# A change to a kernel

A Trainium2 kernel in raw Bass. Each change is traced through the code before it is run; then its result is given, and at the end why.

## The inputs

The reference program's inputs, by name, type and shape:

~~~text
L0_attn_x: float32 [4, 1024, 256]
L0_attn_Wq: float32 [256, 256]
L0_attn_Wk: float32 [256, 256]
L0_attn_Wv: float32 [256, 256]
L0_attn_Wf1: float32 [256, 32]
L0_attn_Wf2: float32 [32, 256]
L0_attn_Wbeta: float32 [256, 8]
L0_attn_Wog1: float32 [256, 32]
L0_attn_Wog2: float32 [32, 256]
L0_attn_norm_w: float32 [256]
L0_attn_Wo: float32 [256, 256]
L0_ffn_w1: float32 [8, 1024, 256]
L0_ffn_w2: float32 [8, 256, 512]
L0_ffn_router_w: float32 [8, 256]
~~~

## The kernel

This version passes the check below. Parts that the changes do not touch are left out, as marked.

~~~python
import numpy as np
from contextlib import ExitStack
from dataclasses import dataclass
import concourse.bass as bass
from concourse import mybir
F32 = mybir.dt.float32
I32 = mybir.dt.int32
U32 = mybir.dt.uint32
ALU = mybir.AluOpType
ACT = mybir.ActivationFunctionType
AX = mybir.AxisListType
P = 128
BATCH, SEQ, DIM = 4, 1024, 256
TOKENS = BATCH * SEQ
KCH = DIM // P
EXPERTS, INNER, TOPK = 8, 512, 2
# ... lines 17 to 19 left out
SLOTS = TOKENS * TOPK // P + EXPERTS - 1
# ... lines 21 to 30 left out
GROUPS = 4
GT = TOKENS // P // GROUPS
LEAD, CHOSEN = 2, GROUPS - 1
HEADS, HD = 8, 32
HQ = P // HD
CHAINS = (HEADS // HQ) * BATCH
RANK = 32
# ... lines 38 to 41 left out
PT = CT * UN
# ... lines 43 to 46 left out
LOW, PAIR = 3, 2
# ... lines 48 to 52 left out
FG = 2 * RANK + HEADS
# ... lines 54 to 116 left out
class Routing(Counting):
    def __init__(self, table, lasting, sb, sem, banks, rw, ident, rows, slot_u):
        super().__init__(lasting, sem("r_own"))
        self.rw, self.ident, self.lower = rw, ident, lasting["lower"]
# ... lines 121 to 124 left out
        self.prob, self.rank, self.both, self.slot, self.pick = (
            sb(n, [P, GT, EXPERTS]) for n in ("prob", "rank", "both", "slot", "pick"))
# ... lines 127 to 131 left out
        (self.s_stat, self.s_var, self.s_ln, self.s_std, self.s_xn, self.s_tr, self.s_xt, self.s_gate, self.s_sub, self.s_exp,
         self.s_both, self.s_cnt, self.s_rows) = (
            sem("r_" + n) for n in "stat var ln std xn tr xt gate sub exp both cnt rows".split())
# ... lines 135 to 191 left out
    def rank_vector(self, dve, g):
# ... lines 193 to 205 left out
        dve.tensor_scalar(r.both[:, :, :], r.rank[:, :, :], float(TOPK), None, ALU.is_lt).then_inc(r.s_both, 1)
# ... lines 207 to 235 left out
        before = r.p_c[g][0].rearrange("p (i e) -> p i e", e=EXPERTS)
# ... lines 237 to 252 left out
    def std_scalar(self, act, g):
# ... lines 254 to 256 left out
        act.activation(self.rstd[:, :], self.rstd[:, :], ACT.Exp, scale=-0.5).then_inc(self.s_std, 1)
# ... lines 258 to 273 left out
    def gate_tensor(self, pe, g, counts=None):
        r, b = self, g % len(self.rows)
        def gate(i):
            n = GT * g + i
            pe.wait_ge(r.s_xt, n + 1)
            if i == 0 and g > 1:
                pe.wait_ge(r.s_sub, g - 1)
            for k in range(KCH):
                t = pe.matmul(r.p_g[g][:, i * EXPERTS:(i + 1) * EXPERTS], r.xt[n % 2][:, k, :], r.rw[:, k, :], start=(k == 0), stop=(k == KCH - 1))
            t.then_inc(r.s_gate, 1)
        for i in range(GT):
# ... lines 285 to 288 left out
            for k in range(KCH):
                t = pe.transpose(r.p_t[n % 2][:, k * P:(k + 1) * P], r.rows[b][:, i, k * P:(k + 1) * P], r.ident[:, :])
            t.then_inc(r.s_tr, 1)
            if i > 0:
                gate(i - 1)
            if i == GT // 2 and counts is not None:
                r.count_tensor(pe, counts)
        gate(GT - 1)
    def late_turn_tensor(self, pe, g, q):
# ... lines 298 to 300 left out
        for i in range(2):
            for k in range(KCH):
                t = pe.transpose(r.late[:, i * DIM + k * P:i * DIM + (k + 1) * P], r.rows[b][:, 2 * q + i, k * P:(k + 1) * P], r.ident[:, :])
# ... lines 304 to 310 left out
    def late_gate_tensor(self, pe, g, q):
        r, n = self, GT * g + 2 * q
        pe.wait_ge(r.s_xt, n + 2)
        for i in range(2):
            for k in range(KCH):
                t = pe.matmul(r.p_g[g][:, (2 * q + i) * EXPERTS:(2 * q + i + 1) * EXPERTS], r.xt[i][:, k, :], r.rw[:, k, :], start=(k == 0), stop=(k == KCH - 1))
            t.then_inc(r.s_gate, 1)
    def count_tensor(self, pe, g):
# ... lines 319 to 322 left out
        flat = r.both[:, :, :].rearrange("p i e -> p (i e)")
# ... lines 324 to 329 left out
class Table:
    def __init__(self, sb, sem, groups):
        self.full = (groups * (TOKENS // GROUPS) * TOPK - EXPERTS * (P - 1)) // (2 * P) * 2
# ... lines 333 to 389 left out
    def rest_entries_vector(self, dve, r):
# ... lines 391 to 395 left out
        rest = t.tile_f[0:1, t.full:SLOTS]
        link(dve.tensor_scalar(rest, rest, t.used[0:1, 0:1], float(t.full), ALU.add, ALU.subtract))
        dve.tensor_copy(t.tile[:, t.full:SLOTS], rest).then_inc(t.s_tab, 1)
# ... lines 399 to 404 left out
def spare_rows(eng, empty, xs, s):
    for m in range(SPARE_TILES):
        eng.dma_start(xs[XS_SPARE + m * P:XS_SPARE + (m + 1) * P, :], empty[:, :]).then_inc(s, 16)
def ffn_first(nc, tag, x_in, x1, a, xs, pool_sems):
    with ExitStack() as ctx:
# ... lines 410 to 415 left out
        psum = [ctx.enter_context(nc.psum_tensor(f"{tag}_bank{i}", [P, 512], F32)) for i in range(8)]
        consts, lasting = constants(sb, SHARED)
        ident, rw = lasting["ident"], sb("rw", [P, KCH, EXPERTS])
# ... lines 419 to 421 left out
        s_x = [sem(f"x{g}") for g in range(GROUPS)]
        x = [sb(f"x{i}", [P, GT, DIM]) for i in range(GROUPS)]
# ... lines 424 to 427 left out
        r = Routing(table, lasting, sb, sem, (psum[0:2], p_g, p_c), rw, ident, [sb(f"rows{i}", [P, GT, XW]) for i in range(GROUPS)],
                    [sb(f"slot_u{i}", [P, TOPK, GT], U32) for i in range(GROUPS)])
        def first_sync(sp):
            for g in range(GROUPS):
                for b in range(BATCH):
                    sp.dma_start(x[g][:, 2 * b:2 * b + 2, :], x_in[b * SEQ + g * PT:b * SEQ + (g + 1) * PT, :].rearrange("(i p) d -> p i d", p=P)).then_inc(s_x[g], 16)
# ... lines 434 to 436 left out
            for g in range(GROUPS):
                sp.wait_ge(s_x[g], 16 * BATCH)
                for b in range(BATCH):
# ... lines 440 to 443 left out
            sp.wait_ge(s_copy, 16 * BATCH * LEAD)
# ... lines 445 to 448 left out
        def first_vector(dve):
            for g in range(CHOSEN + 1):
                dve.wait_ge(s_x[g], 16 * BATCH)
# ... lines 452 to 480 left out
        def first_gpsimd(pool):
# ... lines 482 to 486 left out
            pool.wait_ge(s_copy, 16 * BATCH * GROUPS)
# ... lines 488 to 490 left out
        late = Late(r, CHOSEN, x[CHOSEN], s_x[CHOSEN], s_cst, 16 * 2, s_init, SPARE_TILES, empty, 16 * TOPK * GT * LEAD,
                    [LEAD, CHOSEN], Slots(None, None, 0, 1, 6, 8, 9, 13))
        experts(nc, sb, sem, psum, a, ident, table, wts, xs, x1, pool_sems, first, late, ahead)
        clear(nc, sems)
def ffn_second(nc, tag, a, table, x2, out, xs, pool_sems):
    with ExitStack() as ctx:
# ... lines 497 to 502 left out
        psum = [ctx.enter_context(nc.psum_tensor(f"{tag}_bank{i}", [P, 512], F32)) for i in range(8)]
        consts, lasting = constants(sb, SHARED)
        ident, rw, s_copy = lasting["ident"], sb("rw", [P, KCH, EXPERTS]), sem("copy")
        s_cst, s_x, s_init = sem("cst"), sem("x"), sem("init")
        x, empty = sb("x", [P, GT, DIM]), sb("empty", [P, XW])
        table.room(sb, sem)
        r = Routing(table, lasting, sb, sem, (psum[0:2], [late_gate(psum)], [late_counts(psum)]), rw, ident,
# ... lines 510 to 514 left out
        def next_sync(sp, load):
# ... lines 516 to 518 left out
            for b in range(BATCH):
                sp.dma_start(x[:, 2 * b:2 * b + 2, :], token_rows(x2, b * SEQ + CHOSEN * PT, PT // P)).then_inc(s_x, 16)
# ... lines 521 to 525 left out
        def first_gpsimd(pool):
            pool.wait_ge(s_cst, 16 * 2)
            table.empty(pool, empty, lasting["part"][:, 0:1])
            pool.wait_ge(s_x, 16 * BATCH)
        def copy_out(sp):
            for g in range(GROUPS):
                rows = slice(g * TOKENS // GROUPS, (g + 1) * TOKENS // GROUPS)
                sp.dma_start(out[rows, :].rearrange("(p i) d -> p (i d)", p=P),
                             x2[rows, :].rearrange("(p i) d -> p (i d)", p=P)).then_inc(s_copy, 16)
            sp.wait_ge(s_copy, 16 * GROUPS)
        wts = Weights(sb, sem)
        first = Front(first_sync, next_sync, None, first_scalar, first_tensor, first_gpsimd)
        late = Late(r, 0, x, s_x, s_cst, 16 * 2, s_init, 0, empty, 16 * TOPK * GT * PASSES,
                    [0], Slots(2, 4, 6, 7, 12, 14, 15, 19))
        ahead = [sb(f"ahead{i}", [P, XW])[:, :] for i in range(AHEAD)]
        experts(nc, sb, sem, psum, a, ident, table, wts, xs, x2, pool_sems, first, late, ahead, copy_out)
# ... lines 542 to 555 left out
class Late:
# ... lines 557 to 559 left out
    s_x: object
# ... lines 561 to 578 left out
class Weights:
    def __init__(self, sb, sem):
        self.w1, self.w2 = sb("w1", [P, EXPERTS * KCH * 2 * INNER]), sb("w2", [P, EXPERTS * ICH * DIM])
        self.s = sem("w")
    def load(self, sp, a, which):
        for e in which:
            if e > 0:
                sp.wait_ge(self.s, 32 * e)
            sp.dma_start(self.w1[:, e * 2048:(e + 1) * 2048].rearrange("p (k f) -> p k f", k=KCH), a["w1t"][e]).then_inc(self.s, 16)
# ... lines 588 to 590 left out
def experts(nc, sb, sem, psum, a, ident, table, wts, xs, total, pool_sems, first_of, late, rows_ahead, finish=None):
    rows = [sb(f"tile{i}", [P, XW]) for i in range(2)]
    ahead = len(rows_ahead)
    rowsT = [sb(f"tileT{i}", [P, KCH * P]) for i in range(2)]
# ... lines 595 to 600 left out
    half_now = [[sb(f"{n}{i}", [P, KCH, INNER]) for i in range(2)] for n in ("gate_now", "up_now")]
# ... lines 602 to 607 left out
    s_xT, s_xTs, s_first, s_place, s_wt = sem("xT"), sem("xTs"), sem("first"), sem("place"), sem("wt")
# ... lines 609 to 615 left out
    def arrived(eng, m, j, b):
        if early(m, ahead - 2):
            eng.wait_ge(s_ahead[m], 16)
        else:
            eng.wait_ge(s_in[b], 16 * j + (16 - 8 * ahead))
    def fetch(eng, copy, m, b, half):
        e = eng.value_load(table.expert[0:1, bass.ds(m, 1)], min_val=0, max_val=EXPERTS - 1)
        eng.wait_ge(wts.s, e * 32 + 32)
        src = w1[:, :].rearrange("p (e k s f) -> p e k s f", e=EXPERTS, k=KCH, s=2)[:, bass.ds(e, 1), :, half, :]
        copy(half_now[half][b][:, :, :], src.rearrange("p e k f -> p (e k) f")).then_inc(s_now[half], 1)
    with nc.Block() as block:
        @block.sync
        def _(sp):
# ... lines 629 to 639 left out
            if first_of.next_sync is not None:
# ... lines 641 to 654 left out
            if finish is not None:
# ... lines 656 to 659 left out
        def _(pe):
            def turn_rows(m, j, b):
# ... lines 662 to 664 left out
                for k in range(KCH):
                    t = pe.transpose(p_x[:, k * P:(k + 1) * P], tile(m, b)[:, k * P:(k + 1) * P], ident[:, :])
                t.then_inc(s_xT, 1)
            def up(m, b, half):
# ... lines 669 to 673 left out
                bank = (p_g if half == 0 else p_u)[b]
                for i in range(ICH):
                    for k in range(KCH):
                        t = pe.matmul(bank[:, i * P:(i + 1) * P],
                                      half_now[half][b][:, k, i * P:(i + 1) * P],
                                      rowsT[b][:, k * P:(k + 1) * P], start=(k == 0), stop=(k == KCH - 1))
# ... lines 680 to 725 left out
        def _(act):
            def route(m):
                if at.moments is not None and m == at.moments + 1:
# ... lines 729 to 737 left out
            def step(m, b, last=False):
# ... lines 739 to 747 left out
                act.activation(inner[b][:, :], p_g[b][:, :], ACT.Silu).then_inc(s_silu, 1)
# ... lines 749 to 764 left out
        def _(dve):
# ... lines 766 to 793 left out
            def route(m):
                if m == at.stats:
                    dve.wait_ge(late.s_x, 16 * BATCH)
                    dve.wait_ge(late.s_cst, late.constants)
                if at.stats is not None and at.stats <= m < at.stats + 2:
# ... lines 799 to 824 left out
            if first_of.vector is not None:
# ... lines 826 to 839 left out
        def _(pool):
            def step(m, j, b):
# ... lines 842 to 845 left out
                pool.indirect_dma_start(total, bass.IndirectOffsetOnAxis(ap=place[b][:, 0:1], axis=0), yout[b][:, :], None,
# ... lines 847 to 866 left out
def attn_constants():
# ... lines 868 to 870 left out
    for g in range(2):
        sel[g * HQ + p // HD, g, p] = -1.0
# ... lines 873 to 875 left out
class Setup:
# ... lines 877 to 879 left out
    vector_end: object
# ... lines 881 to 883 left out
def attn(nc, x1, x2, xs, w, f_scr, table, pool_sems):
    cst = w
    with ExitStack() as ctx:
# ... lines 887 to 889 left out
        psum = [ctx.enter_context(nc.psum_tensor(f"at_bank{i}", [P, 512], F32)) for i in range(2)]
# ... lines 891 to 893 left out
        wq, wk, wv, wo = (last(n, [P, KCH, DIM]) for n in ("wq", "wk", "wv", "wo"))
        nw, rw = last("nw", [P, KCH]), last("rw", [P, KCH, EXPERTS])
        wcat = last("wcat", [P, KCH, FG])
        wrank = last("wrank", [P, DIM])
        consts, lasting = constants(last, sum(CONSTS.values()))
        ident, headsum, headcol = (lasting[n] for n in ("ident", "headsum", "headcol"))
# ... lines 900 to 908 left out
        fg = last("fg", [FG, BATCH * PT])
        kept_rows, kept_slots = last("kept_rows", [P, GT, XW]), last("kept_slots", [P, TOPK, GT], U32)
        xT = gt[:, :, :].rearrange("p (k c) t -> p k (c t)", k=KCH)
        S = last("S", [P, CHAINS, HD])
# ... lines 913 to 915 left out
        s_w, s_const, s_init, s_stat, *s_x = kept
        begin = ctx.enter_context(ExitStack())
        first_rows = {n: begin.enter_context(nc.sbuf_tensor(f"begin_{n}", [P, BATCH * PT // P, DIM], F32)) for n in ("xa", "ya")}
        first_rows["stats"] = begin.enter_context(nc.sbuf_tensor("begin_stats", [P, BATCH * PT // P, 6], F32))
        loads = 16 * 10
        def setup_sync(sp):
            for b in range(BATCH):
                sp.dma_start(first_rows["xa"][:, 2 * b:2 * b + 2, :], token_rows(x1, b * SEQ, PT // P)).then_inc(s_x[b // 2], 16)
            sp.dma_start(consts[:, :], cst["consts"]).then_inc(s_const, 16)
            for dst, src in ((wcat, "wcat"), (wk, "wk"), (rw, "rwt")):
                sp.dma_start(dst[:, :, :], w[src]).then_inc(s_w, 16)
            sp.dma_start(nw[:, :], w["nw"]).then_inc(s_w, 16)
            sp.wait_ge(s_w, loads)
        def setup_scalar(act):
# ... lines 930 to 935 stand in the diff
        def setup_vector(dve):
            dve.memset(epsk[:, :], EPS)
            dve.memset(eps4[:, :], 4 * EPS)
            dve.memset(mask[:, :], 1.0).then_inc(s_init, 1)
            dve.wait_ge(s_init, 1)
            dve.memset(mask[:, :].rearrange("p (u s) -> p u s", s=GS)[:, :, 0:1], 0.0)
            dve.memset(S[:, :, :], 0.0)
            xa, stats = first_rows["xa"], first_rows["stats"]
            for h in range(2):
                dve.wait_ge(s_x[h], 16 * BATCH // 2)
                for i in range(h * BATCH * PT // P // 2, (h + 1) * BATCH * PT // P // 2):
                    dve.bn_stats(stats[:, i, :], xa[:, i, :]).then_inc(s_stat, 1)
            dve.wait_ge(s_stat, BATCH * PT // P)
        def setup_vector_end(dve):
# ... lines 950 to 955 left out
            for c in range(KCH):
                dve.tensor_scalar(wo[:, c, :], wo[:, c, :], nw[:, c:c + 1], None, ALU.mult)
            Routing.start(dve, table, lasting)
        setup = Setup(setup_sync, setup_scalar, setup_vector, setup_vector_end, s_const, s_w, loads)
# ... lines 960 to 968 left out
        def routing(sb, sem, banks):
            return Routing(table, lasting, sb, sem, banks, rw, ident, [kept_rows], [kept_slots])
# ... lines 971 to 974 left out
        def rows(sb, z, b, begins):
            b["o"], b["xr"] = sb("o", [P, CHAINS, PT], at=z), sb("xr", [P, BATCH * PT // P, DIM], at=z)
            if begins:
                b["xa"], b["ya"] = (sb(n, [P, BATCH * PT // P, DIM], at=z) for n in ("xa", "ya"))
                b["stats"] = sb("stats", [P, BATCH * PT // P, 6], at=z)
        def one(tag, s, nxt):
            scope, sb, sem, sems = emission(tag)
            with scope:
                b = fetched(sem)
                decays_and_triangles(nc, sb, sem, psum, s, env, nxt is None)
                with ExitStack() as z:
                    rows(sb, z, b, nxt is not None)
# ... lines 987 to 990 left out
        with scope:
            between(nc, sb, sem, psum, None, 0, env, {"o": None, "xr": None, **first_rows}, routing, setup)
# ... lines 993 to 998 left out
QUARTERS = [(g, c) for g in range(2) for c in range(2)]
BY_TIME = [(g, c) for c in range(2) for g in range(2)]
def both(t, g, c):
    return t[:, g * BATCH + 2 * c:g * BATCH + 2 * c + 2, :].rearrange("p c t -> p (c t)")
def between(nc, sb, sem, psum, prev, nxt, env, z, routing, setup=None):
    (x2, xs, wq, wk, wo, wcat, wrank, ident, headsum, epsk, eps4, k, q, kb, gt, xT, fg, lf, table, pool_sems) = (
        env[n] for n in ("x2 xs wq wk wo wcat wrank ident headsum epsk eps4 k q kb gt xT fg lf table pool_sems").split())
    o, xr, xa, ya, stats = (z[n] for n in ("o", "xr", "xa", "ya", "stats"))
    ends, begins = prev is not None, nxt is not None
    routes = ends and begins
    NT = BATCH * PT // P
# ... lines 1010 to 1013 left out
    with ExitStack() as scope:
# ... lines 1015 to 1021 left out
        s_fg, s_fgc, s_bt, s_beta = sem("fg"), sem("fgc"), sem("bt"), sem("beta")
        s_mm, s_ev, s_lv, s_rv = sem("mm"), sem("ev"), sem("lv"), sem("rv")
# ... lines 1024 to 1030 left out
        with nc.Block() as block:
            @block.sync
            def _(sp):
                stores = 0
                if setup is not None:
                    setup.sync(sp)
                if ends:
                    for b in range(BATCH):
# ... lines 1039 to 1044 left out
            def _(pool):
                if ends:
                    for j, (g, c) in enumerate(BY_TIME):
                        pool.wait_ge(s_y, j + 1)
                        pool.tensor_tensor(sqy[j][:, :], both(o, g, c), both(o, g, c), ALU.mult).then_inc(s_sqy, 1)
                if begins:
                    for j, (g, c) in enumerate(QUARTERS):
                        pool.wait_ge(s_ev, j + 1)
                        pool.tensor_tensor(sqk[j][:, :], both(k, g, c), both(k, g, c), ALU.mult).then_inc(s_sq, 1)
            @block.tensor
            def _(pe):
                def job(j):
                    t, w, g, c = JOBS[j]
                    if j >= 3:
                        pe.wait_ge(s_ev, j - 2)
                    for kc in range(KCH):
                        i = pe.matmul(psum[j % 3][:, :], w[:, kc, g * P:(g + 1) * P], xT[:, kc, c * 512:(c + 1) * 512],
                                      start=(kc == 0), stop=(kc == KCH - 1))
                    i.then_inc(s_mm, 1)
                if setup is not None:
                    pe.wait_ge(setup.s_const, 16)
                for first in (0, 2):
# ... lines 1067 to 1069 left out
                    for i in range(2 * first, 2 * first + 4) if begins else ():
# ... lines 1071 to 1073 left out
                        for c in range(KCH):
                            t = pe.transpose(psum[i % 2][:, c * P:(c + 1) * P], xn[:, i, c * P:(c + 1) * P], ident[:, :])
                        t.then_inc(s_tr, 1)
                if begins:
                    if setup is not None:
                        pe.wait_ge(setup.s_w, setup.loads)
                    for c in range(2):
                        pe.wait_ge(s_xt, NT // 2 * (c + 1))
                        for kc in range(KCH):
                            t = pe.matmul(psum[2 + c][0:FG, :], wcat[:, kc, :], xT[:, kc, c * 512:(c + 1) * 512],
                                          start=(kc == 0), stop=(kc == KCH - 1))
                        t.then_inc(s_fg, 1)
                if ends:
                    for i in range(NT):
# ... lines 1088 to 1092 left out
                        for g in range(2):
                            t = pe.matmul(psum[i % 2][:, 0:DIM], o[:, g * BATCH + b, half * P:(half + 1) * P], wo[:, g, :], start=(g == 0), stop=(g == 1))
                        t.then_inc(s_wo, 1)
                if begins:
                    pe.wait_ge(s_fgc, 2)
                    for j, (g, c) in enumerate(QUARTERS):
                        if ends:
                            pe.wait_ge(s_ly, j + 1)
                        pe.matmul(psum[4 + j][:, :], wrank[0:RANK, g * P:(g + 1) * P], fg[0:RANK, c * 512:(c + 1) * 512],
# ... lines 1102 to 1109 left out
                if begins:
                    for j in range(4, 8):
                        job(j)
                    for j in range(4):
                        pe.wait_ge(s_sq, j + 1)
                        pe.wait_ge(s_ev, min(j + 5, 8))
# ... lines 1116 to 1119 left out
                    for j, (g, c) in enumerate(QUARTERS):
                        pe.wait_ge(s_lf, j + 1)
                        pe.matmul(psum[4 + j][:, :], wrank[2 * RANK:FG, g * P:(g + 1) * P], fg[2 * RANK:FG, c * 512:(c + 1) * 512],
                                  start=True, stop=True).then_inc(s_bb, 1)
            @block.scalar
            def _(act):
                def job(j):
                    t, w, g, c = JOBS[j]
                    act.wait_ge(s_mm, j + 1)
                    act.activation(both(t, g, c), psum[j % 3][:, :], ACT.Silu).then_inc(s_ev, 1)
                def turn(i):
                    act.wait_ge(s_tr, i + 1)
                    act.copy(xT[:, :, i * P:(i + 1) * P], psum[i % 2][:, 0:DIM].rearrange("p (k t) -> p k t", k=KCH)).then_inc(s_xt, 1)
                act.preload_act_table_set("natural_log_exp_and_others")
                if setup is not None:
                    setup.scalar(act)
                if begins:
# ... lines 1137 to 1139 left out
                    act.activation(rstd[:, :], rstd[:, :], ACT.Exp, scale=-0.5).then_inc(s_std, 1)
                def spread(j):
                    act.wait_ge(s_ssy, j + 1)
                    act.activation(ry[j][:, :], psum[4 + j][:, :], ACT.Ln, bias=eps4[:, 0:1], scale=1.0 / HD).then_inc(s_ly, 1)
                def inverse_root(j):
                    act.wait_ge(s_ly, j + 1)
                    act.activation(ry[j][:, :], ry[j][:, :], ACT.Exp, scale=-0.5).then_inc(s_ry, 1)
                def decayed(j):
                    act.wait_ge(s_a, j + 1)
                    act.activation(lg[j][:, :], lg[j][:, :], ACT.Exp, scale=-1.0).then_inc(s_e, 1)
# ... lines 1150 to 1152 left out
                for first in (0, 2):
                    if ends and (first == 0 or not begins):
                        spread(first)
                        spread(first + 1)
# ... lines 1157 to 1160 left out
                    if ends and first == 2 and begins:
                        spread(2)
                        spread(3)
# ... lines 1164 to 1166 left out
                if begins:
                    for c in range(2):
                        act.wait_ge(s_fg, c + 1)
                        act.copy(fg[:, c * 512:(c + 1) * 512], psum[2 + c][0:FG, :]).then_inc(s_fgc, 1)
# ... lines 1171 to 1178 left out
                elif begins:
# ... lines 1180 to 1183 left out
                if begins:
# ... lines 1185 to 1188 left out
                    act.activation(fg[2 * RANK:FG, :], fg[2 * RANK:FG, :], ACT.Tanh, scale=0.5).then_inc(s_bt, 1)
# ... lines 1190 to 1192 left out
                    for first in (0, 2):
# ... lines 1194 to 1197 left out
                        for j in two:
                            act.wait_ge(s_n1, j + 1)
                            act.activation(rn[j][:, :], rn[j][:, :], ACT.Exp, scale=-0.5).then_inc(s_n2, 1)
            @block.vector
            def _(dve):
# ... lines 1203 to 1207 left out
                def log_f(j):
                    g, c = QUARTERS[j]
                    dve.wait_ge(s_l, j + 1)
                    dve.scalar_tensor_tensor(
                        out=lf[:, g * BATCH + 2 * c:g * BATCH + 2 * c + 2, :].rearrange("p c (u s) -> p (c u) s", s=GS)[:, :, 1:GS],
                        in0=psum[4 + j][:, :].rearrange("p (u t) -> p u t", t=CT), scalar=0.0,
                        in1=lg[j][:, :].rearrange("p (u t) -> p u t", t=CT), op0=ALU.min, op1=ALU.subtract).then_inc(s_lf, 1)
                if setup is not None:
                    setup.vector(dve)
# ... lines 1217 to 1226 left out
                for first in (0, 2):
                    if ends:
                        for g, c in BY_TIME[first:first + 2]:
                            dve.scalar_tensor_tensor(out=both(o, g, c), in0=both(gt, g, c), scalar=1.0, in1=both(o, g, c), op0=ALU.add, op1=ALU.mult).then_inc(s_y, 1)
# ... lines 1231 to 1237 left out
                if ends:
                    for j, (g, c) in enumerate(BY_TIME):
                        dve.wait_ge(s_ry, j + 1)
                        dve.tensor_tensor(both(o, g, c), both(o, g, c), ry[j][:, :], ALU.mult).then_inc(s_yn, 1)
                    for i in range(NT + 1):
                        if i < NT:
                            dve.wait_ge(s_wo, i + 1)
                            dve.tensor_tensor(xr[:, i, :], xr[:, i, :], psum[i % 2][:, 0:DIM], ALU.add).then_inc(s_out, 1)
                        if i > 0 and routes:
                            dve.wait_ge(s_out, i)
                            r.stats_vector(dve, xr, i - 1)
                if routes:
                    r.moments_vector(dve, 0)
                    r.norm_vector(dve, 0, xr)
                    for j in range(3):
                        log_f(j)
# ... lines 1254 to 1259 stand in the diff
                    dve.wait_ge(s_bt, 1)
                    dve.tensor_scalar(fg[2 * RANK:FG, :], fg[2 * RANK:FG, :], 1.0, None, ALU.add).then_inc(s_beta, 1)
                    for j, (g, c) in enumerate(QUARTERS):
                        dve.wait_ge(s_n2, j + 1)
                        dve.tensor_tensor(both(k, g, c), both(k, g, c), rn[j][:, :], ALU.mult).then_inc(s_kn, 1)
# ... lines 1265 to 1272 stand in the diff
    HALVES = CHAINS // 2
    with ExitStack() as outer:
        a_sb = sb("a_sb", [P, CHAINS * UN, PAIR * RW], at=outer)
        a_top = sb("a_top", [P, CHAINS * UN, RW], at=outer)
        s_tk, s_tst = sem("tk"), [sem(f"tst{i}") for i in range(2)]
        fsum = [sb(f"fsum{i}", [P, UN // 4 * FE], at=outer) for i in range(2)]
        tk = sb("tk", [P, HQ, FE], at=outer)
        def chain(n):
            return n // 2 + HALVES * (n % 2)
        def regroup(sp, n):
# ... lines 1283 to 1285 left out
        with ExitStack() as scope:
# ... lines 1287 to 1327 left out
            with nc.Block() as block:
                @block.vector
                def _(dve):
# ... lines 1331 to 1342 left out
                    def differences(n):
# ... lines 1344 to 1347 left out
                        for l, T in enumerate(LEVELS[:LOW]):
# ... lines 1349 to 1387 left out
                def _(pool):
                    def two(t, c):
                        return t[:, c, :].rearrange("p (n r) -> p n r", r=2)
                    for n in range(CHAINS):
# ... lines 1392 to 1395 left out
                        both = qb[:, :, c, :].rearrange("p a (n r) -> p n a r", r=2)
# ... lines 1397 to 1408 left out
                        pool.tensor_tensor(out[:, :, 0:4].rearrange("p n (a r) -> p n a r", r=2), kf2.unsqueeze(2).to_broadcast([P, NB, 2, 2]), both, ALU.mult)
# ... lines 1410 to 1418 left out
                def _(act):
# ... lines 1420 to 1435 left out
                    def exps(n):
# ... lines 1437 to 1440 left out
                        for l in (1, 2, 0):
                            T = LEVELS[l]
                            act.activation(level(E, l)[:, :, 0:T], level(d[b], l)[:, :, 0:T], ACT.Exp, scale=-1.0)
# ... lines 1444 to 1486 left out
                def _(pe):
                    def tiles(bank, u0, lo, hi):
                        for uu in range(UN // 2):
                            for h in range(HQ):
                                r = slice(HD * h, HD * h + HD)
                                t = pe.matmul(bank[r, uu * 2 * RW:(uu + 1) * 2 * RW],
# ... lines 1493 to 1517 left out
                def _(sp):
                    for n in range(CHAINS):
# ... lines 1520 to 1522 left out
                        for x in range(4):
                            sp.dma_start(f_scr[chain(n), :, x * UN // 4 * FE:(x + 1) * UN // 4 * FE],
                                         fsum[n % 2][x * HD:x * HD + HQ, :]).then_inc(s_tst[n % 2], 16)
# ... lines 1526 to 1529 left out
def invert(nc, scope, sb, sem, psum, s, env, a_sb, a_top, tk, s_tk):
    ident, ta, mask, xT, fg, wv, wrank, v, gt = (env[n] for n in "ident ta mask xT fg wv wrank v gt".split())
    def tb(name, shape):
        return sb(name, shape, at=scope)
    ng, tm = tb("ng", [P, HQ * HS]), tb("tm", [P, HQ * HS])
    aq = tb("aq", [P, CT, HQ, SUB])
    zz, pr = tb("zz", [P, HQ * CT * CT]), tb("pr", [P, 3, HQ * CT * CT])
    s_zero, s_one, s_tp, s_ev, s_fine = sem("zero"), sem("one"), sem("tp"), sem("gev"), sem("fine")
    s_diag, s_aq, s_tc, s_bk, s_bke = sem("diag"), sem("aq"), sem("tc"), sem("bk"), sem("bke")
    s_inv, s_val, s_vale, s_acc = sem("inv"), sem("val"), sem("vale"), sem("acc")
    VALUES = [(t, g, c) for t in (v, gt) for g, c in QUARTERS]
    KEYS, GROUPS = 4 * LOW, 6 * LOW
    SIZES = (2, 4, 8, 16)
    SMALL = sum(2 * (2 * m - 1) for m in SIZES[:-1])
    TERMS = (0, 1, 2, 3, 5, 7, 9, 11, 15, 13)
    FORMED = (1, 2, 3, 7, 10, 13, 16, 19, 21, 22)
    PRODUCT, PARTS = FORMED[-1], len(TERMS)
    ring = [pr[:, i, :] for i in range(3)] + [zz[:, :]] + [
        a_top[:, :, :].rearrange("p g x -> p (g x)")[:, i * HQ * CT * CT:(i + 1) * HQ * CT * CT] for i in range(3)]
    def term(x):
# ... lines 1550 to 1557 stand in the diff
    tc = a_sb[:, :, :].rearrange("p g c -> p (g c)")[:, 0:SUB * HQ * SUB].rearrange("p (j h i) -> p j h i", j=SUB, h=HQ)
    def place(n):
        return (LOW - 1 - n // 4, n % 4) if n < KEYS else (LOW - 1 - (n - KEYS) // 2, 4 + n % 2)
    def column(n, cc):
        level, x = place(n)[0], 4 * place(n)[1] + cc
        return a_sb[:, :, (level - 1) * RW + x] if level > 0 else a_top[:, :, x]
    def runs(n):
        level, gq = place(n)
        T = LEVELS[level]
        out = []
        per = 2 * T if gq < 4 else T
        base = 4 * (gq if gq < 4 else gq - 4)
        cc = 0
        while cc < 4:
            m, xx = (base + cc) // per, (base + cc) % per
            cnt = min(4 - cc, per - xx)
            row0 = 4 * T * m + 2 * T + xx if gq < 4 else 2 * T * m + T + xx
            out.append((cc, cnt, gq >= 4, row0, 4 * T * m, 2 * T * m, 2 * T))
            cc += cnt
        return out
    def sums(first, inner):
        return bass.AP(tensor=tk, offset=first, ap=[[HQ * FE, P]] + inner)
    def inverse(eng):
        n = [0]
        def step(ins):
            n[0] += 1
            ins.then_inc(s_inv, 1)
            if n[0] > 1:
                eng.wait_ge(s_inv, n[0] - 1)
        for size, m in enumerate(SIZES[:-1]):
            if size == 0:
                eng.wait_ge(s_fine, 1)
            else:
                eng.wait_ge(s_ev, 4 * size)
            blocks = HQ * SUB // (2 * m)
            def blk(t, j0, nj, i0, ni, dj=SUB, di=1):
                return bass.AP(tensor=t, offset=j0 * SUB + i0,
                               ap=[[HQ * HS, P], [2 * m * (SUB + 1), blocks], [dj, nj], [di, ni]])
# ... lines 1596 to 1607 left out
            def step_wait():
                eng.wait_ge(s_inv, n[0])
            def zmult(x):
                kk = m - 1 - x
                dst = z if x == 0 else pv[x % 3]
                return eng.tensor_tensor(dst[:, :, :, 0:kk + 1], blk(ng, m, m, kk, kk + 1, di=0), blk(tm, kk, m, 0, kk + 1, dj=0), ALU.mult)
            def zadd(x):
                kk = m - 1 - x
                return eng.tensor_tensor(z[:, :, :, 0:kk + 1], z[:, :, :, 0:kk + 1], pv[x % 3][:, :, :, 0:kk + 1], ALU.add)
            def xmult(kk):
                rows = m - kk
                out = blk(tm, m, m, 0, m) if kk == 0 else pv[kk % 3][:, :, 0:rows, :]
                return eng.tensor_tensor(out, blk(tm, m + kk, rows, m + kk, m, di=0), z[:, :, kk:kk + 1, :].to_broadcast([P, blocks, rows, m]), ALU.mult)
            def xadd(kk):
                rows = m - kk
                out = blk(tm, m + kk, rows, 0, m)
                return eng.tensor_tensor(out, out, pv[kk % 3][:, :, 0:rows, :], ALU.add)
# ... lines 1625 to 1627 left out
        def blk(t, j0, nj, i0, ni, dj=SUB, di=1):
            return bass.AP(tensor=t, offset=j0 * SUB + i0, ap=[[HQ * HS, P], [SUB * (SUB + 1), HQ], [dj, nj], [di, ni]])
        def zterm(x):
            kk = CT - 1 - x
            return eng.tensor_tensor(term(x)[:, :, :, 0:kk + 1], blk(ng, CT, CT, kk, kk + 1, di=0), blk(tm, kk, CT, 0, kk + 1, dj=0), ALU.mult)
        def xterm(x):
            rows = CT - x
            return eng.tensor_tensor(term(x)[:, :, 0:rows, :], blk(tm, CT + x, rows, CT + x, CT, di=0), z_sum[:, :, x:x + 1, :].to_broadcast([P, HQ, rows, CT]), ALU.mult)
        def zpair(x):
            a, b = term(x)[:, :, :, 0:CT - 1 - x], term(x + 1)[:, :, :, 0:CT - 1 - x]
            return eng.tensor_tensor(a, a, b, ALU.add)
# ... lines 1639 to 1649 stand in the diff
                    eng.wait_ge(s_acc, PARTS * p + x // 2 - 1)
                step(one(x))
                if x in (5, 7, 9, 11, 13):
                    step(two(x - 2))
            step(two(CT - 3))
        assert n[0] == SMALL + 2 * PRODUCT
# ... lines 1656 to 1673 stand in the diff
                    t = pe.transpose(back_bank(n)[:, cc * P:(cc + 1) * P], src.rearrange("p h i -> p (h i)"), ident[:, :])
                t.then_inc(s_bk, 1)
            def total(p, y):
                x = TERMS[y]
                pe.wait_ge(s_inv, SMALL + PRODUCT * p + FORMED[y])
                if p == 0:
                    for half in range(2):
                        heads = slice(half * HQ // 2, (half + 1) * HQ // 2)
                        t = pe.matmul(z_sum[:, heads, :, 0:CT - x], ident[:, :], term(x)[:, heads, :, 0:CT - x],
                                      start=(y == 0), stop=(y == PARTS - 1), skip_group_check=True)
                else:
                    H = CT // 2
                    if x < H:
                        pe.matmul(x_sum[0][:, :, x:H, :], ident[:, :], term(x)[:, :, 0:H - x, :],
                                  start=(y == 0), stop=(x == H - 1), skip_group_check=True)
                    first = max(x, H)
# ... lines 1690 to 1727 stand in the diff
        @block.scalar
        def _(act):
            def zeros(shape):
                return bass.AP(tensor=mask, offset=0, ap=[[UN * GS, P]] + [[0, n] for n in shape])
            def rest():
                for m in (1,) + SIZES:
                    blocks = HQ * SUB // (2 * m)
                    dst = bass.AP(tensor=tm, offset=m, ap=[[HQ * HS, P], [2 * m * (SUB + 1), blocks], [SUB, m], [1, m]])
                    act.copy(dst, zeros((blocks, m, m))).then_inc(s_zero, 1)
                act.copy(aq[:, :, :, :], zeros((CT, HQ, SUB))).then_inc(s_zero, 1)
                act.wait_ge(s_zero, len(SIZES) + 2)
                act.wait_ge(s_tk, 16 * CHAINS)
                for x in range(2):
                    dst = bass.AP(tensor=aq, offset=x, ap=[[HQ * CT * SUB, P], [SUB, HQ], [2 * (HQ * SUB + 2), CT // 2], [HQ * SUB + 2, 2]])
# ... lines 1742 to 1753 stand in the diff
                        src = bank[part, :, cc:cc + cnt, l, l0:l0 + width]
                        dst = (aq[:, :, :, :].rearrange("p t h i -> p h t i") if isq else ngv)[part, :, row0:row0 + cnt, i0:i0 + width]
                        i = act.copy(dst, src)
                i.then_inc(s_ev, 1)
            def compact(rows, cols, src=None):
                src = tmv[:, :, rows, cols] if src is None else src
                act.copy(tc[:, rows, :, cols], src.rearrange("p h j i -> p j h i")).then_inc(s_tc, 1)
            def back(n):
                act.wait_ge(s_bk, n + 1)
# ... lines 1763 to 1789 stand in the diff
            dve.memset(tm[:, :].rearrange("p (h j s) -> p h j s", h=HQ, s=SUB + 1)[:, :, :, 0:1], 1.0).then_inc(s_one, 1)
            dve.wait_ge(s_tk, 16 * CHAINS)
            dst = bass.AP(tensor=tm, offset=SUB, ap=[[HQ * HS, P], [4 * (SUB + 1), HQ * CT // 2], [2 * (SUB + 1), 2]])
            dve.tensor_copy(dst, sums(0, [[12, HQ * CT // 2], [1, 2]])).then_inc(s_diag, 1)
            dst = bass.AP(tensor=ng, offset=2 * SUB, ap=[[HQ * HS, P], [4 * (SUB + 1), HQ * CT // 2], [SUB, 2], [1, 2]])
            dve.tensor_copy(dst, sums(6, [[12, HQ * CT // 2], [2, 2], [1, 2]])).then_inc(s_fine, 1)
            dve.wait_ge(s_one, 1)
            dve.wait_ge(s_diag, 1)
            inverse(dve)
def scan(nc, sb, sem, psum, s, env, z, nxt):
    k, q, kb, v, eg, ek, ta, S = (env[n] for n in "k q kb v eg ek ta S".split())
    o, xa, stats, s_pre, s_nxt = (z[n] for n in ("o", "xa", "stats", "pre", "nxt"))
    NT = BATCH * PT // P
# ... lines 1803 to 1805 left out
    with ExitStack() as scope:
# ... lines 1807 to 1823 left out
        with nc.Block() as block:
            @block.sync
            def _(sp):
                if nxt is not None:
                    for b in range(BATCH):
                        sp.dma_start(xa[:, 2 * b:2 * b + 2, :], pass_rows(env["x1"], nxt, b)).then_inc(s_nxt, 16)
                for b in range(BATCH):
                    sp.wait_ge(s_S[1], 2 * b + 5)
                    sp.dma_start(z["xr"][:, 2 * b:2 * b + 2, :], pass_rows(env["x1"], s, b)).then_inc(s_pre, 16)
                sp.wait_ge(s_pre, 16 * BATCH)
# ... lines 1834 to 1859 left out
            def _(pe):
                def step(u, b):
                    def tiles(product):
                        for c in range(HC):
                            for h in range(HQ):
# ... lines 1865 to 1925 left out
            def _(dve):
# ... lines 1927 to 1929 left out
                def step(u, b, last, row=None):
# ... lines 1931 to 1943 left out
                    if row is not None:
# ... lines 1945 to 1962 left out
                if nxt is not None:
                    dve.wait_ge(s_nxt, 16 * BATCH)
                with dve.Fori(STAT // 2, (STAT + NT) // 2) as j:
                    for b in range(2):
                        step(2 * j + b, b, False, 2 * j + b - STAT if nxt is not None else None)
                step(UN - 2, 0, False)
                step(UN - 1, 1, True)
                if nxt is not None:
# ... lines 1971 to 1973 left out
def macaron(nc, a, x, out):
    def scratch(name, shape):
        return nc.dram_tensor(name, shape, F32, kind="Internal").ap()
    with ExitStack() as ctx:
# ... lines 1978 to 1984 left out
        attn(nc, x1, x2, xs, a, scratch("f", [CHAINS, HQ, UN * FE]), table, pool_sems[1])
        ffn_second(nc, "ffn2", a, table, x2, out, xs, pool_sems[1])
def layouts(i):
    def chunks(w):
        return w.reshape(KCH, P, -1).transpose(1, 0, 2)
    w = {n: i["L0_attn_" + n] for n in "Wq Wk Wv Wf1 Wf2 Wbeta Wog1 Wog2 norm_w Wo".split()}
    return {
        "x": i["L0_attn_x"].reshape(TOKENS, DIM),
        "wq": chunks(w["Wq"]), "wk": chunks(w["Wk"]), "wv": chunks(w["Wv"]), "wo": chunks(w["Wo"]),
        "wcat": chunks(np.concatenate([w["Wf1"], w["Wog1"], w["Wbeta"]], 1)),
        "wf2": w["Wf2"], "wog2": w["Wog2"], "nw": w["norm_w"].reshape(KCH, P).T,
        "w1t": i["L0_ffn_w1"].transpose(0, 2, 1).reshape(EXPERTS, KCH, P, 2 * INNER).transpose(0, 2, 1, 3),
        "w2t": i["L0_ffn_w2"].transpose(0, 2, 1).reshape(EXPERTS, ICH, P, DIM).transpose(0, 2, 1, 3),
        "rwt": i["L0_ffn_router_w"].T.reshape(KCH, P, EXPERTS).transpose(1, 0, 2),
        **ffn_constants(), **attn_constants(),
    }
def kernel(**inputs):
# ... lines 2002 to 2012 left out
    return r.results[0]["out_0_dram"].reshape(BATCH, SEQ, DIM)
~~~

## The check

Each version is built for the chip and then run in the instruction-level simulator with its race detector on. The run must end, and the outputs must be finite and agree with the reference within bounds. A version can fail by a data race, a semaphore race, a deadlock, NaN or inf, wrong values, a read of memory that it has not written, or a refusal by the build. The simulator fills memory that was never written with NaN and refuses most reads of bytes that still belong to an earlier tile.

## Change 1, to the kernel above

~~~diff
--- before.py
+++ after.py
@@ -930,6 +930,8 @@
             act.dma_start(wrank[0:RANK, :], w["wf2"]).then_inc(s_w, 16)
             act.dma_start(wrank[RANK:2 * RANK, :], w["wog2"]).then_inc(s_w, 16)
             act.dma_start(wrank[2 * RANK:FG, :], cst["negsel"]).then_inc(s_w, 16)
+            for h in range(2):
+                act.wait_ge(s_x[h], 16 * BATCH // 2)
             for dst, src in ((wq, "wq"), (wv, "wv"), (wo, "wo")):
                 act.dma_start(dst[:, :, :], w[src]).then_inc(s_w, 16)
             act.wait_ge(s_init, 1)
@@ -1254,6 +1256,8 @@
                     r.logits_vector(dve, 0)
                     r.choose_vector(dve, 0, lambda: log_f(3))
                 elif begins:
+                    if setup is not None:
+                        setup.vector_end(dve)
                     for j in range(4):
                         log_f(j)
                 if begins:
@@ -1265,8 +1269,6 @@
                         dve.wait_ge(s_kn, j + 1)
                         dve.wait_ge(s_bb, j + 1)
                         dve.tensor_tensor(both(kb, g, c), both(k, g, c), psum[4 + j][:, :], ALU.mult).then_inc(s_kb, 1)
-                if setup is not None:
-                    setup.vector_end(dve)
 def decays_and_triangles(nc, sb, sem, psum, s, env, last=False):
     (k, kf, kfk, q, kb, qb, lf, eg, ek, mask, headcol, f_scr) = (
         env[n] for n in "k kf kfk q kb qb lf eg ek mask headcol f_scr".split())
@@ -1550,8 +1552,10 @@
         return ring[x % len(ring)].rearrange("p (b j i) -> p b j i", b=HQ, j=CT)
     z_sum = env["wide"][:, :].rearrange("p (b j i) -> p b j i", b=HQ, j=CT)
     x_sum = [psum[i][:, :].rearrange("p (b j i) -> p b j i", b=HQ, j=CT // 2) for i in range(2)]
+    def forth_bank(n):
+        return psum[n % 8] if n < KEYS else psum[n % 4]
     def back_bank(n):
-        return psum[n] if n < 8 else psum[4 + n % 4]
+        return psum[4 + n % 4]
     def square(t):
         return t[:, :].rearrange("p (h x) -> p h x", h=HQ)[:, :, 0:SUB * SUB].rearrange("p h (j i) -> p h j i", i=SUB)
     ngv, tmv = square(ng), square(tm)
@@ -1639,11 +1643,13 @@
         def xpair(x):
             a, b = term(x)[:, :, 1:CT - x, :], term(x + 1)[:, :, 0:CT - 1 - x, :]
             return eng.tensor_tensor(a, a, b, ALU.add)
-        eng.wait_ge(s_ev, GROUPS)
+        eng.wait_ge(s_ev, KEYS)
         for p, one, two in ((0, zterm, zpair), (1, xterm, xpair)):
             if p > 0:
                 eng.wait_ge(s_acc, PARTS)
             for x in range(CT):
+                if (p, x) == (0, 4):
+                    eng.wait_ge(s_ev, GROUPS)
                 if 7 <= x <= 10:
                     eng.wait_ge(s_acc, PARTS * p + x - 6)
                 elif x in (12, 14):
@@ -1656,18 +1662,23 @@
     with nc.Block() as block:
         @block.gpsimd
         def _(pool):
+            pool.wait_ge(s_ev, GROUPS)
             scatter(pool, env["kept_rows"], env["kept_slots"], env["xs"], env["pool_sems"]["scat"])
             pool.wait_ge(env["pool_sems"]["scat"], (s + 1) * (16 * TOPK * GT))
         @block.tensor
         def _(pe):
-            for n in range(GROUPS):
-                if n >= 8:
+            def forth(n):
+                if n >= KEYS:
+                    pe.wait_ge(s_ev, n - 3)
+                elif n >= 8:
                     pe.wait_ge(s_ev, n - 7)
                 for cc in range(4):
-                    t = pe.transpose(psum[n % 8][:, cc * P:(cc + 1) * P], column(n, cc), ident[:, :])
+                    t = pe.transpose(forth_bank(n)[:, cc * P:(cc + 1) * P], column(n, cc), ident[:, :])
                 t.then_inc(s_tp, 1)
             def back(n):
-                if n >= 8:
+                if n < 4:
+                    pe.wait_ge(s_vale, 5 + n)
+                else:
                     pe.wait_ge(s_bke, n - 3)
                 for cc in range(4):
                     src = aq[:, 4 * n + cc, :, :] if n < 4 else tc[:, 4 * (n - 4) + cc, :, :]
@@ -1690,38 +1701,41 @@
                     t = pe.matmul(x_sum[1][:, :, first - H:H, :], ident[:, :], term(x)[:, :, first - x:CT - x, :],
                                   start=(y == 0), stop=(y == PARTS - 1), skip_group_check=True)
                 t.then_inc(s_acc, 1)
+            def value(j):
+                t, g, c = VALUES[j]
+                pe.wait_ge(s_ev, 5 + j)
+                for kc in range(KCH):
+                    t = pe.matmul(psum[4 + j][:, :], wv[:, kc, g * P:(g + 1) * P], xT[:, kc, c * 512:(c + 1) * 512],
+                                  start=(kc == 0), stop=(kc == KCH - 1))
+                t.then_inc(s_val, 1)
+            def gate(j):
+                t, g, c = VALUES[j]
+                pe.wait_ge(s_vale, j - 3)
+                pe.matmul(psum[j][:, :], wrank[RANK:2 * RANK, g * P:(g + 1) * P], fg[RANK:2 * RANK, c * 512:(c + 1) * 512],
+                          start=True, stop=True).then_inc(s_val, 1)
+            for n in range(KEYS):
+                forth(n)
+            for j in range(4):
+                value(j)
+            for n in range(KEYS, GROUPS):
+                forth(n)
+            for j in range(4, 8):
+                gate(j)
             pe.wait_ge(s_ev, GROUPS)
             pe.wait_ge(s_aq, 3)
-            for n in range(4):
-                back(n)
-            for j, (t, g, c) in enumerate(VALUES):
-                if j < 4:
-                    pe.wait_ge(s_bke, j + 1)
-                    for kc in range(KCH):
-                        t = pe.matmul(psum[j][:, :], wv[:, kc, g * P:(g + 1) * P], xT[:, kc, c * 512:(c + 1) * 512],
-                                      start=(kc == 0), stop=(kc == KCH - 1))
-                else:
-                    pe.wait_ge(s_vale, j - 3)
-                    t = pe.matmul(psum[j % 4][:, :], wrank[RANK:2 * RANK, g * P:(g + 1) * P], fg[RANK:2 * RANK, c * 512:(c + 1) * 512], start=True, stop=True)
-                t.then_inc(s_val, 1)
-            pe.wait_ge(s_vale, len(VALUES))
-            for p in range(2):
-                for y in range(PARTS):
-                    total(p, y)
-                    if (p, y) == (0, 3):
-                        pe.wait_ge(s_tc, 2)
-                        back(4)
-                    elif (p, y) == (0, 5):
-                        back(5)
-                    elif (p, y) == (1, 2):
-                        back(6)
-                    elif (p, y) == (1, 4):
-                        back(7)
-                    elif (p, y) == (1, 6):
-                        pe.wait_ge(s_tc, 3)
-                        back(8)
-                    elif (p, y) == (1, 7):
-                        back(9)
+            for y in range(PARTS):
+                total(0, y)
+                if 1 <= y <= 4:
+                    back(y - 1)
+                if y == 5:
+                    pe.wait_ge(s_tc, 2)
+                if 5 <= y <= 8:
+                    back(y - 1)
+            for y in range(PARTS):
+                total(1, y)
+            pe.wait_ge(s_tc, 3)
+            back(8)
+            back(9)
             pe.wait_ge(s_tc, 4)
             back(10)
             back(11)
@@ -1742,12 +1756,10 @@
                     act.copy(dst, sums(2 + 2 * x, [[FE, HQ], [12, CT // 2], [1, 2]])).then_inc(s_aq, 1)
                 dst = bass.AP(tensor=aq, offset=HQ * SUB, ap=[[HQ * CT * SUB, P], [SUB, HQ], [2 * HQ * SUB + 4, CT // 2], [1, 2]])
                 act.copy(dst, sums(10, [[FE, HQ], [12, CT // 2], [1, 2]])).then_inc(s_aq, 1)
-            for n in range(GROUPS):
-                if n == KEYS:
-                    rest()
+            def spread(n):
                 act.wait_ge(s_tp, n + 1)
                 level = place(n)[0]
-                bank = psum[n % 8][:, :].rearrange("p (c h l i) -> p h c l i", c=4, h=HQ, l=2)
+                bank = forth_bank(n)[:, :].rearrange("p (c h l i) -> p h c l i", c=4, h=HQ, l=2)
                 parts = [(slice(0, P), level - 1)] if level > 0 else [(slice(0, P // 2), 0), (slice(P // 2, P), 1)]
                 for cc, cnt, isq, row0, i0, l0, width in runs(n):
                     for part, l in parts:
@@ -1763,27 +1775,34 @@
                 col = SUB + 4 * n if n < 4 else 4 * (n - 4)
                 act.copy(ta[:, :, :, col:col + 4].rearrange("p u c j -> p c u j"),
                          back_bank(n)[:, :].rearrange("p (j c u) -> p c u j", j=4, c=CHAINS)).then_inc(s_bke, 1)
-            for n in range(4):
-                back(n)
+            def value(j):
+                t, g, c = VALUES[j]
+                act.wait_ge(s_val, j + 1)
+                act.activation(both(t, g, c), psum[4 + j][:, :], ACT.Silu).then_inc(s_vale, 1)
+            def gate(j):
+                t, g, c = VALUES[j]
+                act.wait_ge(s_val, j + 1)
+                act.activation(both(t, g, c), psum[j][:, :], ACT.Tanh, scale=0.5).then_inc(s_vale, 1)
+            for n in range(KEYS):
+                spread(n)
             act.preload_act_table_set("silu_and_others")
-            for j, (t, g, c) in enumerate(VALUES):
-                act.wait_ge(s_val, j + 1)
-                if j < 4:
-                    act.activation(both(t, g, c), psum[j][:, :], ACT.Silu).then_inc(s_vale, 1)
-                else:
-                    act.activation(both(t, g, c), psum[j % 4][:, :], ACT.Tanh, scale=0.5).then_inc(s_vale, 1)
+            rest()
+            for j in range(4):
+                value(j)
+            for n in range(KEYS, GROUPS):
+                spread(n)
+            for j in range(4, 8):
+                gate(j)
             act.wait_ge(s_inv, SMALL)
             compact(slice(0, CT), slice(0, SUB))
             compact(slice(CT, SUB), slice(CT, SUB))
-            for n in range(4, 8):
+            for n in range(8):
                 back(n)
             act.wait_ge(s_acc, PARTS + TERMS.index(CT // 2 - 1) + 1)
             compact(slice(CT, CT + CT // 2), slice(0, CT), x_sum[0])
-            for n in range(8, 10):
-                back(n)
             act.wait_ge(s_acc, 2 * PARTS)
             compact(slice(CT + CT // 2, SUB), slice(0, CT), x_sum[1])
-            for n in range(10, 12):
+            for n in range(8, 12):
                 back(n)
         @block.vector
         def _(dve):
~~~

### Trace

1. The diff in order.
 - `setup_scalar`: ACT waits on `s_x[0]` and `s_x[1]` before issuing the `wq`, `wv`, `wo` loads.
 - `between`, DVE: `setup.vector_end` moves from the end to before `log_f` in the `elif begins` arm.
 - `forth_bank`: groups 12..17 use `psum[n % 4]`. `back_bank`: always `psum[4 + n % 4]`.
 - `inverse`: the wait `s_ev >= GROUPS` becomes `KEYS`, and `GROUPS` is waited at `(p, x) == (0, 4)`.
 - Pool: waits `s_ev >= GROUPS` before the scatter.
 - PE: `forth`, `value`, `gate`, `back` and `total` are reordered, with new waits on `s_ev`, `s_vale`, `s_bke`, `s_tc`.
 - ACT: `spread`, `value`, `gate`, `compact` and `back` are reordered to match.

2. Setup waits. Can ACT wait for ever, or too short? `setup_sync` issues four loads with `.then_inc(s_x[b // 2], 16)`, so each semaphore reaches 32. The wait is `16 * BATCH // 2` = 32, the full count; the Trainium skill's DMA page says only the full count means all data landed. Sync issues those loads first and waits on `s_w` only at its end. The `s_w` total is unchanged: sync gives 3 + 1, ACT gives 3 + 3, which is 160 = `loads`. No cycle forms.

3. `vector_end`. The call with `setup` is `between(..., None, 0, ...)`, so `ends` is False, `begins` True and `routes` False. The `elif begins` arm runs, and the call is made exactly once. Its printed body scales `wo` by `nw` and calls `Routing.start`. This `between` uses `wo` only under `if ends`, so nobody reads it here. Lines 950 to 955 are left out, including whatever waits stand before the scaling; the call moves with them. Printed code shows no product of the later DVE steps that the body needs.

4. Banks for the forward groups. KEYS = 12, GROUPS = 18. Groups 0..7 take banks 0..7. Group 8 waits `s_ev >= 1`, group 11 waits 4, so banks 0..3 are evacuated first. Group 12 goes to bank 0 and waits `n - 3` = 9, which covers spread(8), the last reader of bank 0. Group 15: bank 3, wait 12, spread(11). Group 16: bank 0, wait 13, spread(12). Group 17: bank 1, wait 14. `spread` reads through the same `forth_bank`.

5. Values and gates. `value(j)` writes bank 4 + j after `s_ev >= 5 + j`; group 4 + j was that bank's only earlier user, and spread(4 + j) raises the count to 5 + j. `gate(4)` writes `psum[4]` after `s_vale >= 1`, the Silu read of bank 4; `gate(7)` waits 4. ACT reads the same banks after `s_val >= j + 1`.
 `xT` is a view of `gt`, so is `gt` overwritten while value matmuls read it? The first Tanh write waits `s_val >= 5`, after all four value matmuls; the skill's TensorE page states that matmuls complete in program order. It closes.

6. Deadlock between PE and ACT. PE runs forth 0..11, value 0..3, forth 12..17, gate 4..7. ACT runs spread 0..11, `rest`, value 0..3, spread 12..17, gate 4..7. PE value(3) needs `s_ev` 8 and forth(15) needs 12, both from spreads that ACT runs before any value wait. Forth(16) needs 13: ACT spread(12) follows values already issued and needs only `s_tp` 13. The orders agree.

7. `aq` and `rest`. `rest` still precedes spread(12), so its zeros come before the query copies, and `s_zero >= 6` matches five copies plus the `aq` copy. PE still waits `s_ev >= 18` and `s_aq >= 3` before any `back`.

8. The relaxed DVE wait. Does `zterm` read `ng` too soon? `spread` writes `ngv` only when `isq` is false, i.e. n < 12, so `KEYS` covers it. The ring has seven slots: three of `pr`, `zz`, three of `a_top`. Terms 0..3 use `pr` and `zz`; term(4) is the first in `a_top`. `column` for groups 16 and 17 has level 0 and reads `a_top`; the wait of 18 at x = 4 comes before that write. `two` first runs at x = 5. Reuse at x = 7 still waits `s_acc >= 1`.

9. Counting and accumulation. Steps formed: x = 0..3 give 1..4, x = 5 gives 6 then 7, x = 7 gives 10, x = 13 gives 19, the end gives 22; these match `FORMED`. The DVE waits reach at most `s_acc` 6 in phase 0 at x = 14. PE total(0, 5) needs FORMED 13, reached in x = 9, so nothing circles.
 Which banks is `wide`? The allocation is left out. The old code used banks 4..7 for `back` while `z_sum` accumulated and was read, and banks 0 and 1 for `x_sum`; so banks 2 and 3 are consistent. Their last other users are groups 14 and 15, evacuated by `s_ev` 18. Interleaved transposes stay in 4..7, so no accumulation bits are cleared.

10. `back` in the loop. After y = 1..4 come back(0..3); back(n) waits `s_vale >= 5 + n`, the gate evacuation of bank 4 + n. After y = 5..8 come back(4..7), waiting `s_bke >= n - 3` = 1..4, the eviction of the same bank. ACT reaches back(0) after `s_inv >= SMALL` and two compacts, needing no totals. back(4) waits `s_tc >= 2`; rows 0..15 of `tc` come from the first compact.
 `tc` lies in `a_sb`, which groups 12..15 read. ACT compacts only after spread(17), hence after `s_tp` 18.

11. The tail. ACT waits `s_acc` 10 + 5 + 1 = 16, compacts `x_sum[0]` (bank 0, whose last write is y = 5), then waits 20 and compacts bank 1. PE in that interval writes bank 1 only. back(8) waits `s_tc` 3 and `s_bke` 5; back(10) waits `s_tc` 4 and 7. ACT evicts 8..11 in order after both compacts, and PE's waits up to back(11) at 8 need only evictions through back(7), already made. No cycle. Rows 16..23 and 24..31 match compacts 3 and 4.

12. Pool. Its `s_ev` wait is met from ACT, and nothing in this block waits on Pool. The scatter is only delayed. `v` is written earlier, but its aliases are not printed; the old code already wrote it with the scatter unordered.

13. Weighing. No fault was found. The riskiest new access is term(4) into `a_top` against transposes 16 and 17, closed by the `s_ev >= GROUPS` wait at `(0, 4)`. Next is the `gt`/`xT` overlap, closed by `s_val`. The residual risk lies in lines 950 to 955 and unprinted aliases. The forecast is a pass.

Verdict before the run: it passes the check (chance of passing: 86 in 100).

### Result

The version passed the check. It also gave the right result on a Trainium2 chip.

## Why change 1 passed

A near version failed with a data race:

~~~text
PsumBankConflict: PSUM bank conflict (core 0): Activation READ(at_bank4) and the earlier PE WRITE(at_bank4) both use PSUM bank 4, partitions 0-31, and nothing orders them: the earlier instruction is PE instruction #2620 and engine Activation is only synchronized with PE instructions through #2598.
Prior Instruction I-5528 :  PE Matmult out=[dt.float32@at_bank4_set:[[512, 128], [1, 512]]] in=[dt.float32@at_gt_set+1024:[[2048, 128], [1, 512]], dt.float32@at_wv_set+256:[[512, 128], [1, 128]]] start_tensor_calc=False stop_tensor_calc=True tile_size=(128, 128) tile_position=(0, 0)  update:S[pass_val]++1
[cut]
~~~

From that version to this one (the hunks that bear on the fault; 2 others are left out):

~~~diff
--- before.py
+++ after.py
@@ -1553,4 +1553,6 @@
     z_sum = env["wide"][:, :].rearrange("p (b j i) -> p b j i", b=HQ, j=CT)
     x_sum = [psum[i][:, :].rearrange("p (b j i) -> p b j i", b=HQ, j=CT // 2) for i in range(2)]
+    def forth_bank(n):
+        return psum[n % 8] if n < KEYS else psum[n % 4]
     def back_bank(n):
         return psum[4 + n % 4]
@@ -1665,9 +1668,11 @@
         @block.tensor
         def _(pe):
-            for n in range(GROUPS):
-                if n >= 8:
+            def forth(n):
+                if n >= KEYS:
+                    pe.wait_ge(s_ev, n - 3)
+                elif n >= 8:
                     pe.wait_ge(s_ev, n - 7)
                 for cc in range(4):
-                    t = pe.transpose(psum[n % 8][:, cc * P:(cc + 1) * P], column(n, cc), ident[:, :])
+                    t = pe.transpose(forth_bank(n)[:, cc * P:(cc + 1) * P], column(n, cc), ident[:, :])
                 t.then_inc(s_tp, 1)
             def back(n):
@@ -1697,15 +1702,24 @@
                                   start=(y == 0), stop=(y == PARTS - 1), skip_group_check=True)
                 t.then_inc(s_acc, 1)
-            for j, (t, g, c) in enumerate(VALUES):
-                bank = psum[4 + j % 4]
-                if j < 4:
-                    pe.wait_ge(s_ev, 5 + j)
-                    for kc in range(KCH):
-                        t = pe.matmul(bank[:, :], wv[:, kc, g * P:(g + 1) * P], xT[:, kc, c * 512:(c + 1) * 512],
-                                      start=(kc == 0), stop=(kc == KCH - 1))
-                else:
-                    pe.wait_ge(s_vale, j - 3)
-                    t = pe.matmul(bank[:, :], wrank[RANK:2 * RANK, g * P:(g + 1) * P], fg[RANK:2 * RANK, c * 512:(c + 1) * 512], start=True, stop=True)
+            def value(j):
+                t, g, c = VALUES[j]
+                pe.wait_ge(s_ev, 5 + j)
+                for kc in range(KCH):
+                    t = pe.matmul(psum[4 + j][:, :], wv[:, kc, g * P:(g + 1) * P], xT[:, kc, c * 512:(c + 1) * 512],
+                                  start=(kc == 0), stop=(kc == KCH - 1))
                 t.then_inc(s_val, 1)
+            def gate(j):
+                t, g, c = VALUES[j]
+                pe.wait_ge(s_vale, j - 3)
+                pe.matmul(psum[j][:, :], wrank[RANK:2 * RANK, g * P:(g + 1) * P], fg[RANK:2 * RANK, c * 512:(c + 1) * 512],
+                          start=True, stop=True).then_inc(s_val, 1)
+            for n in range(KEYS):
+                forth(n)
+            for j in range(4):
+                value(j)
+            for n in range(KEYS, GROUPS):
+                forth(n)
+            for j in range(4, 8):
+                gate(j)
             pe.wait_ge(s_ev, GROUPS)
             pe.wait_ge(s_aq, 3)
@@ -1743,10 +1757,8 @@
                 dst = bass.AP(tensor=aq, offset=HQ * SUB, ap=[[HQ * CT * SUB, P], [SUB, HQ], [2 * HQ * SUB + 4, CT // 2], [1, 2]])
                 act.copy(dst, sums(10, [[FE, HQ], [12, CT // 2], [1, 2]])).then_inc(s_aq, 1)
-            for n in range(GROUPS):
-                if n == KEYS:
-                    rest()
+            def spread(n):
                 act.wait_ge(s_tp, n + 1)
                 level = place(n)[0]
-                bank = psum[n % 8][:, :].rearrange("p (c h l i) -> p h c l i", c=4, h=HQ, l=2)
+                bank = forth_bank(n)[:, :].rearrange("p (c h l i) -> p h c l i", c=4, h=HQ, l=2)
                 parts = [(slice(0, P), level - 1)] if level > 0 else [(slice(0, P // 2), 0), (slice(P // 2, P), 1)]
                 for cc, cnt, isq, row0, i0, l0, width in runs(n):
~~~

The easiest place to break was a bank of 4 to 7 shared by a forward group and a value matmul.

In the near version PE ran all 18 groups into `psum[n % 8]`, so group 12 used bank 4 after group 4. The loop over `VALUES` at j = 0 then wrote `psum[4 + j % 4]`, bank 4, behind `pe.wait_ge(s_ev, 5 + j)`. A count of 5 covers the evacuation of group 4, not group 12, which needs 13.

The message shows it. Its writer adds to `pass_val`, reads `wv` at +256 and has start False, stop True: kc = 1 of value 0. If only matmuls and transposes are numbered, five groups of four transposes and two value matmuls come after #2598, up to and including #2620, so #2598 ends group 12. The unnamed reader is likely the Activation copy of group 12, which waits only `s_tp` 13.

Here `psum[n % 8] if n < KEYS else psum[n % 4]` keeps groups 12 to 17 in banks 0 to 3, so 5 + j covers the only earlier group in the value's bank. `pe.wait_ge(s_ev, n - 3)` guards the reuse: group 12 waits 9, past the copy of group 8. `spread` reads through the same `forth_bank`.

The rule is in the message and in the skill's PSUM page: two engines on one bank and quadrant must be ordered.

The trace in hindsight. The forecast was right. Steps 4 and 5 decided it: group 12 in bank 0 after `s_ev` 9, and "group 4 + j was that bank's only earlier user". Step 13 ranked `a_top` as riskiest; the near run broke on bank 4, which those steps had closed. Step 1 is false where it lists "new waits on" `s_tc`: the PE waits for 2, 3 and 4 all stood before; those for 2 and 3 only moved, and the one for 4 stayed in front of `back(10)`. The other counts hold on recounting: 22 formed steps per phase, `s_acc` 16 and 20, `s_bke` up to 8. Step 9 guessed the banks of `wide`, and steps 3 and 12 rested on left-out lines; the pass shows no fault there in the simulator, and the chip run gave the right result.

To carry over. When matmuls are moved into PSUM banks that a modulo loop also uses, list every loop index that lands in each bank and check that the wait count covers the last one before the write, not just the first.
